# A change to a kernel

A Trainium2 kernel in raw Bass. Each change is traced through the code before it is run; then its result is given, and at the end why.

## The reference

~~~python
import numpy as np
import jax
import jax.numpy as jnp
def _softmax(x, axis=-1):
    return jax.nn.softmax(x, axis=axis)
def _gelu(x):
    return jax.nn.gelu(x, approximate=True)
def _silu(x):
    return jax.nn.silu(x)
def _sigmoid(x):
    return jax.nn.sigmoid(x)
def _layernorm(x, axis=-1, eps=1e-05):
    m = jnp.mean(x, axis=axis, keepdims=True)
    v = jnp.var(x, axis=axis, keepdims=True)
    return (x - m) / jnp.sqrt(v + eps)
def _scatter_add(tgt, idx, src, axis=0):
    return tgt.at[idx].add(src)
def _segment_sum(src, seg, n):
    return jax.ops.segment_sum(src, seg, n)
kernel_name = 'mk_adaln_ffn_d1_seqx_r4_2280d0'
def setup_inputs(seed: int=0):
    np.random.seed(seed)
    _w = jnp.asarray
    def _rec_inputs():
        import jax
        import jax.numpy as jnp
        _rk = jax.random.key(seed)
        x = 8.748e-05 + 1 * jax.random.normal(jax.random.fold_in(_rk, 1), (64, 64, 512), jnp.float32)
        _lenS = 64 - jax.random.randint(jax.random.fold_in(_rk, 7), (64,), 0, max(1, 64 // 4) + 1, jnp.int32)
        _lenS2 = 64 - jax.random.randint(jax.random.fold_in(_rk, 8), (64,), 0, max(1, 64 // 4) + 1, jnp.int32)
        cond_2048 = -9.80646e-05 + 1.00041 * jax.random.normal(jax.random.fold_in(_rk, 11), (64, 512), jnp.float32)
        return (x, cond_2048)
    x, cond_2048 = _rec_inputs()
    def _L0_cond_setup():
        import jax, jax.numpy as jnp
        import numpy as np
        DT = 0.01
        EPSILON = 0.08
        ALPHA = 0.7
        BETA = 0.8
        CLAMP = 20.0
        B, T, N = (64, 128, 512)
        def _derivative(q, p, drive, coupling, bias):
            i_couple = jnp.tanh(q) @ coupling.T
            dq = q - q ** 3 / 3.0 - p + drive + i_couple + bias
            dp = EPSILON * (q + ALPHA - BETA * p)
            return (dq, dp)
        def _rk4_step(q, p, drive, coupling, bias):
            dq1, dp1 = _derivative(q, p, drive, coupling, bias)
            dq2, dp2 = _derivative(q + 0.5 * DT * dq1, p + 0.5 * DT * dp1, drive, coupling, bias)
            dq3, dp3 = _derivative(q + 0.5 * DT * dq2, p + 0.5 * DT * dp2, drive, coupling, bias)
            dq4, dp4 = _derivative(q + DT * dq3, p + DT * dp3, drive, coupling, bias)
            q_next = q + DT / 6.0 * (dq1 + 2 * dq2 + 2 * dq3 + dq4)
            p_next = p + DT / 6.0 * (dp1 + 2 * dp2 + 2 * dp3 + dp4)
            q_next = jnp.clip(q_next, -CLAMP, CLAMP)
            p_next = jnp.clip(p_next, -CLAMP, CLAMP)
            return (q_next, p_next)
        key = jax.random.key(seed)
        k1, k2, k3, k4 = jax.random.split(key, 4)
        return {'q0': jax.random.normal(k1, (B, N), dtype=jnp.float32), 'p0': jax.random.normal(k2, (B, N), dtype=jnp.float32), 'input_drive_seq': jax.random.normal(k3, (B, T, N), dtype=jnp.float32), 'coupling': jax.random.normal(k4, (N, N), dtype=jnp.float32) * 0.01, 'bias': jnp.zeros((N,), dtype=jnp.float32)}
    _L0_cond_all = _L0_cond_setup()
    _L0_cond_in = {k: v for k, v in _L0_cond_all.items() if k in ('coupling', 'bias')}
    del _L0_cond_all
    def _L0_ffn_setup():
        import jax, jax.numpy as jnp
        import numpy as np
        TOPK = 2
        N_EXPERTS = 8
        ROUTE_SCALE = 1.0
        key = jax.random.key(seed)
        ks = jax.random.split(key, 7)
        B, T, C = (4, 512, 512)
        H = 352
        HS = 704
        E = N_EXPERTS
        s = 0.02
        return {'x': jax.random.normal(ks[0], (B, T, C), jnp.float32), 'gate_w': jax.random.normal(ks[1], (E, C), jnp.float32) * s, 'gate_bias': jnp.zeros((E,), jnp.float32), 'shared_gw': jax.random.normal(ks[2], (2 * HS, C), jnp.float32) * s, 'shared_dw': jax.random.normal(ks[3], (C, HS), jnp.float32) * s, 'up_w': jax.random.normal(ks[4], (E, 2 * H, C), jnp.float32) * s, 'down_w': jax.random.normal(ks[5], (E, C, H), jnp.float32) * s}
    _L0_ffn_all = _L0_ffn_setup()
    _L0_ffn_in = {k: v for k, v in _L0_ffn_all.items() if k in ('gate_w', 'gate_bias', 'shared_gw', 'shared_dw', 'up_w', 'down_w')}
    del _L0_ffn_all
    return {'x': x, 'cond_2048': cond_2048, 'L0_cond_coupling': _L0_cond_in['coupling'], 'L0_cond_bias': _L0_cond_in['bias'], 'L0_ffn_gate_w': _L0_ffn_in['gate_w'], 'L0_ffn_gate_bias': _L0_ffn_in['gate_bias'], 'L0_ffn_shared_gw': _L0_ffn_in['shared_gw'], 'L0_ffn_shared_dw': _L0_ffn_in['shared_dw'], 'L0_ffn_up_w': _L0_ffn_in['up_w'], 'L0_ffn_down_w': _L0_ffn_in['down_w']}
def reference(x, cond_2048, L0_cond_coupling, L0_cond_bias, L0_ffn_gate_w, L0_ffn_gate_bias, L0_ffn_shared_gw, L0_ffn_shared_dw, L0_ffn_up_w, L0_ffn_down_w):
    import jax
    import jax.numpy as jnp
    def _L0_cond_ref(q0, p0, input_drive_seq, coupling, bias):
        import jax, jax.numpy as jnp
        import numpy as np
        DT = 0.01
        EPSILON = 0.08
        ALPHA = 0.7
        BETA = 0.8
        CLAMP = 20.0
        B, T, N = (64, 128, 512)
        def _derivative(q, p, drive, coupling, bias):
            i_couple = jnp.tanh(q) @ coupling.T
            dq = q - q ** 3 / 3.0 - p + drive + i_couple + bias
            dp = EPSILON * (q + ALPHA - BETA * p)
            return (dq, dp)
        def _rk4_step(q, p, drive, coupling, bias):
            dq1, dp1 = _derivative(q, p, drive, coupling, bias)
            dq2, dp2 = _derivative(q + 0.5 * DT * dq1, p + 0.5 * DT * dp1, drive, coupling, bias)
            dq3, dp3 = _derivative(q + 0.5 * DT * dq2, p + 0.5 * DT * dp2, drive, coupling, bias)
            dq4, dp4 = _derivative(q + DT * dq3, p + DT * dp3, drive, coupling, bias)
            q_next = q + DT / 6.0 * (dq1 + 2 * dq2 + 2 * dq3 + dq4)
            p_next = p + DT / 6.0 * (dp1 + 2 * dp2 + 2 * dp3 + dp4)
            q_next = jnp.clip(q_next, -CLAMP, CLAMP)
            p_next = jnp.clip(p_next, -CLAMP, CLAMP)
            return (q_next, p_next)
        drive_tbn = jnp.swapaxes(input_drive_seq, 0, 1)
        def scan_fn(carry, drive):
            q, p = carry
            q, p = _rk4_step(q, p, drive, coupling, bias)
            return ((q, p), q)
        (_, _), q_trace_tbn = jax.lax.scan(scan_fn, (q0, p0), drive_tbn)
        return jnp.swapaxes(q_trace_tbn, 0, 1)
    def _L0_ffn_ref(x, gate_w, gate_bias, shared_gw, shared_dw, up_w, down_w):
        import jax, jax.numpy as jnp
        import numpy as np
        TOPK = 2
        N_EXPERTS = 8
        ROUTE_SCALE = 1.0
        B, T, C = x.shape
        xf = x.reshape(-1, C)
        yg = xf @ shared_gw.T
        y, g = jnp.split(yg, 2, axis=-1)
        shared = jax.nn.silu(g) * y @ shared_dw.T
        scores = jax.nn.sigmoid(xf @ gate_w.T)
        _, topk_idx = jax.lax.top_k(scores + gate_bias, TOPK)
        w = jnp.take_along_axis(scores, topk_idx, axis=-1)
        w = w / jnp.sum(w, axis=-1, keepdims=True) * ROUTE_SCALE
        out = jnp.zeros_like(xf)
        for e in range(N_EXPERTS):
            we = jnp.sum(jnp.where(topk_idx == e, w, 0.0), axis=-1)
            gu = xf @ up_w[e].T
            g_e, u_e = jnp.split(gu, 2, axis=-1)
            h = jax.nn.silu(g_e) * u_e
            out = out + h @ down_w[e].T * we[:, None]
        return (shared + out).reshape(B, T, C)
    x = x + _L0_ffn_ref(_L0_cond_ref(cond_2048, cond_2048, x, L0_cond_coupling, L0_cond_bias), L0_ffn_gate_w, L0_ffn_gate_bias, L0_ffn_shared_gw, L0_ffn_shared_dw, L0_ffn_up_w, L0_ffn_down_w)
    return x
_drawn_inputs = setup_inputs
def setup_inputs(seed=0):
    import zlib
    import numpy as np
    out = dict(_drawn_inputs(seed))
    spreads = {'L0_cond_bias': (0.0, 0.8), 'L0_ffn_gate_bias': (0.0, 0.452)}
    factors = {'L0_cond_coupling': 8.0,
     'L0_ffn_gate_w': 3.994,
     'L0_ffn_up_w': 2.968,
     'L0_ffn_down_w': 3.002}
    for name, (base, spread) in spreads.items():
        noise = np.random.default_rng([zlib.crc32(name.encode()), seed]).standard_normal(out[name].shape)
        drawn = base * np.exp(spread * noise) if base else spread * noise
        out[name] = jnp.asarray(drawn.astype(out[name].dtype))
    for name, factor in factors.items():
        out[name] = (out[name] * factor).astype(out[name].dtype)
    return out
~~~

## The kernel

This version passes the check below. Parts that the changes do not touch are left out, as marked.

~~~python
from contextlib import ExitStack
import numpy as np
import concourse.bass as bass
from concourse import mybir
F32 = mybir.dt.float32
F16 = mybir.dt.float16
I32 = mybir.dt.int32
ACT = mybir.ActivationFunctionType
ALU = mybir.AluOpType
AXIS = mybir.AxisListType
P = 128
B, T, N = 64, 64, 512
NC = N // P
E = 8
H = 352
TOKENS = B * T
TILES = TOKENS // P
# ... lines 18 to 21 left out
HK = [(k, min(P, H - k)) for k in range(0, H, P)]
# ... lines 23 to 25 left out
SW = 2.0 ** 8
SX = 2.0 ** 11
ST = 2.0 ** 15
SH = 2.0 ** 4
ROW = N + 1 + E
IOW = 16 * -(-ROW // 16)
REGION = TOKENS + P
NO_ROWS = E * REGION
TAGS = 4
SLOTS = (TOKENS * 2 + E * (P - 1)) // P + 1
# ... lines 36 to 88 left out
def route_of(tile):
    if tile == TILES:
# ... lines 91 to 97 left out
for n in range(TILES + 1):
    ready = full_tiles(FIRST_OF[listed_groups(n)])
    X_AT.append(2 if n >= XFIRST_TILE and ready >= X0[n] + (3 if n == TILES else 2) else 0)
    X0.append(X0[n] + X_AT[n])
XTILE = X_AT.index(2)
assert all(X_AT[XTILE:])
XFIRST = X0[TILES + 1]
JOBS0 = [0, 0]
JOB_OF = []
for n in range(1, TILES + 1):
# ... lines 108 to 113 stand in the diff
        self.jobs0 = JOBS0[tile] if jobs is None else jobs
        self.x0 = X0[tile] if xjobs is None else xjobs
    def tiles(self, per, off=0, local=0):
        return per * (self.tile + off) + local
    def jobs(self, j):
        return self.jobs0 + j
    def xjobs(self, x, per=1, local=0):
        return per * (self.x0 + x) + local
ENDING = Pos(TILES)
def tail_pos(it):
    return Pos(TILES + 1, JOBS0[TILES + 1] + 2 * it, XFIRST + 2 * it)
NTAIL = (SLOTS - XFIRST) // 2
assert SLOTS % 2 == 0
def build(nc, drive, cond, rows, coupling, bias, gate, gate_bias, up, down, out, xs):
    with ExitStack() as ctx:
        def sb(name, shape, dt=F32):
            return ctx.enter_context(nc.sbuf_tensor(name, shape, dt))
        def pb(name, shape, dt=F32):
            return ctx.enter_context(nc.psum_tensor(name, shape, dt))
        arena = sb("arena", [P, (E + 2) * W16 + AHEAD], F16)
        w = arena[:, 0:(E + 2) * W16].rearrange("p (e c) -> p e c", c=W16)
        late = [arena[:, (E + 2) * W16 + i * 2 * N:(E + 2) * W16 + (i + 1) * 2 * N] for i in range(3)]
        cw = sb("cw", [P, 2, NC, N], F16)
        gw = sb("gw", [P, 2, NC, E], F16)
        gb = sb("gb", [P, E])
        bias_sb = sb("bias_sb", [P, NC])
        q = [sb(f"q{i}", [P, NC, B]) for i in range(3)]
        p = [sb(f"p{i}", [P, NC, B]) for i in range(3)]
        q, p = q + [q[2]], p + [p[2]]
        base = sb("base", [P, NC, B])
        vel = sb("vel", [P, NC, B])
        ref = sb("ref", [P, NC, B])
# ... lines 146 to 152 stand in the diff
        x_t = [late[i].rearrange("p (c t) -> p c t", t=P) for i in range(2)]
        y = [late[2].bitcast(F32), sb("y1", [P, N])]
        ident = sb("ident", [P, P])
        upper = sb("upper", [P, P], F16)
        ones = sb("ones", [P, P], F16)
        desc = sb("desc", [P, E])
        r = {k: sb("r_" + k, [P, GM * E]) for k in "sc z zt lo key o1 o2".split()}
        chosen = sb("chosen", [P, GM * E], F16)
        fresh, upto, first_at, away, here = (sb(k, [P, E]) for k in "fresh upto first_at away here".split())
        unit = sb("unit", [P, E])
        steps_of = sb("steps_of", [P, GM])
        best, which, part = (sb(k, [P, GM]) for k in "best which part".split())
        count = sb("count", [P, E])
        rem = sb("rem", [P, E])
        code = sb("code", [P, E])
        eidx = sb("eidx", [P, E])
        cols = sb("cols", [P, 6 + TAGS])
        slots_of, filled = (cols[:, c:c + 1] for c in range(2))
        lst, lv = cols[:, 2:4], cols[:, 4:6]
# ... lines 172 to 178 stand in the diff
        ps_u = pb("ps_u", [P, 512])
        ps_t = pb("ps_t", [P, len(HK), P])
# ... lines 181 to 186 stand in the diff
        names = ("blank cond_in consts_in consts set_up zeroed bias_rdy "
                 "w_up0 w_up1 w_up2 w_up3 w_up4 w_up5 w_up6 w_up7 w_up8 w_up9 "
                 "w_down0 w_down1 w_down2 w_down3 w_down4 w_down5 w_down6 w_down7 w_down8 w_down9 "
                 "w_in0 w_in1 w_in2 w_in3 w_in4 w_hi w_lo w_scaled w_lo_pool "
# ... lines 191 to 197 stand in the diff
        s = {n: ctx.enter_context(nc.semaphore(n)) for n in names}
        first_buf = [half.bitcast(F32) for half in late]
        def all_sent(eng, groups):
# ... lines 201 to 230 left out
        def piece_hi(eng, n):
# ... lines 232 to 235 left out
            if k == NC:
                eng.wait_ge(s[f"w_down{e}"], 16 * len(HK))
            split_until(eng, max(n - 2, 0))
            eng.activation(hi, raw, ACT.Copy, scale=SW).then_inc(s["w_hi"], 1)
        def piece_scaled(eng, n):
            raw, _, _ = piece(n)
            eng.activation(raw, raw, ACT.Copy, scale=SW).then_inc(s["w_scaled"], 1)
        def piece_lo(eng, n):
            raw, hi, lo = piece(n)
            if BY_POOL[n]:
                eng.wait_ge(s["w_scaled"], sum(BY_POOL[:n + 1]))
                eng.tensor_tensor(lo, raw, hi, ALU.subtract).then_inc(s["w_lo_pool"], 1)
# ... lines 248 to 254 stand in the diff
        @block.sync
        def _(sp):
            sp.dma_start(q[0][:], cond).then_inc(s["cond_in"], 16)
            for n, (src, cols, _, _) in enumerate(first_pieces):
                sp.dma_start(first_buf[n][:, 0:cols], src).then_inc(s[f"w_in{n}"], 16)
            sp.dma_start(bias_sb[:], bias).then_inc(s["consts_in"], 16)
            sp.dma_start(gb[:], gate_bias.rearrange("(a n) -> a n", a=1).to_broadcast([P, E])).then_inc(s["consts_in"], 16)
            for t in range(STEPS):
                sp.dma_start(drv[t][:], drive[t]).then_inc(s[f"drv_in{t}"], 16)
            for e in range(2):
                up_load(sp, e)
                down_load(sp, e)
            sp.wait_ge(s["zeroed"], 1)
            sp.dma_start(out[TOKENS:TOKENS + P, :], res[:]).then_inc(s["blank"], 16)
            sp.wait_ge(s["set_up"], 1)
            sp.dma_start(xs[NO_ROWS:NO_ROWS + P, :], io[:, 0, 0, 0:ROW]).then_inc(s["stored"], 16)
            def drive_in(pos, st):
                t = pos.tiles(STEPS, 0, st + STEPS)
                sp.wait_ge(s["qsum"], pos.tiles(3 * STEPS, 0, 3 * st + 2))
                sp.dma_start(drv[st][:], drive[t]).then_inc(s[f"drv_in{st}"], 16)
            def expert_rows_in(pos, x, row):
                slot = pos.xjobs(x)
                if slot >= 2:
                    sp.wait_ge(s["up_mm"], JOB_OF[slot - 2] + 1)
                sp.dma_start_transpose(x_t[slot % 2][:], xs[bass.ds(row, P), 0:N].bitcast(F16)).then_inc(
                    s[f"x_t_in{slot % 2}"], 16)
            def expert_tags_in(pos, x, row, e):
                slot = pos.xjobs(x)
# ... lines 283 to 289 stand in the diff
            def rows_of_state(pos):
                g = group_of(pos.tile - 1)
                j = pos.tile - 1 - FIRST_OF[g]
                sp.wait_ge(s["qp_rdy"], pos.tiles(STEPS))
                if g >= 2 and j == 0:
                    sp.wait_ge(s[f"sent1{g % 2}"], 16 * sum(GROUPS[g % 2:g:2]))
                    sp.wait_ge(s[f"sent2{g % 2}"], 16 * sum(GROUPS[g % 2:g:2]))
                sp.dma_start_transpose(io[:, g % 2, j, 0:N].bitcast(F16).rearrange("p (c n) -> p c n", n=P),
                                       qp[:].rearrange("p a k t -> p (a k t)")).then_inc(s["rows_rdy"], 16)
            def listed(pos, x0, x1, off, most):
                at, n = pos.xjobs(x0, 1, off), x1 - x0
                _, found = nc.values_load_multi_w_load_instructions(
                    todo[0:1, at:at + n],
                    engines=[mybir.EngineType.SP], min_val=0, max_val=most)
                return dict(zip(range(x0, x1), found))
            def rows_of(pos, x0, x1):
# ... lines 306 to 311 stand in the diff
                sp.dma_start(res[:], rows[r0:r0 + P, :]).then_inc(s["res_in"], 16)
            def result_out(pos):
                r0 = pos.tiles(P, -1)
# ... lines 315 to 320 stand in the diff
                    listed_now = listed_groups(pos.tile)
                    sp.wait_ge(s["todo_rdy"], listed_now)
                    row = rows_of(pos, 0, 3 if last else 2)
                    all_sent(sp, listed_now)
                    expert_rows_in(pos, 0, row[0])
                    e = experts_of(pos, 0, 3 if last else 2)
                for i in range(GS):
                    if pos.tiles(GS, 0, i) in LOAD_AT:
                        e, is_up = LOAD_AT[pos.tiles(GS, 0, i)]
# ... lines 330 to 335 stand in the diff
                        expert_rows_in(pos, 1, row[1])
                        expert_tags_in(pos, 0, row[0], e[0])
                    if ffn and i == 6:
# ... lines 339 to 341 left out
                    if experts and i == 7:
                        expert_tags_in(pos, 1, row[1], e[1])
                    if last and i == 6:
                        all_sent(sp, len(GROUPS))
                        sp.dma_start(io[:, 0, 0, 0:ROW], xs[NO_ROWS:NO_ROWS + P, :]).then_inc(s["fill_in"], 16)
                    if last and i == 7:
                        expert_rows_in(pos, 2, row[2])
                return (row[2], e[2]) if last else None
            for n in range(TILES):
                if n == 1:
                    sp.wait_ge(s["blank"], 16)
                if n == XTILE:
# ... lines 354 to 361 stand in the diff
            sp.wait_ge(s["todo_rdy"], len(GROUPS) + 1)
            for it in range(1, NTAIL):
                pos = tail_pos(it)
                row = rows_of(pos, -1, 2)
                expert_rows_in(pos, 0, row[0])
                e = experts_of(pos, -1, 1)
                expert_tags_in(pos, -1, row[-1], e[-1])
                expert_rows_in(pos, 1, row[1])
                expert_tags_in(pos, 0, row[0], e[0])
            end = Pos(0, xjobs=SLOTS)
            expert_tags_in(end, -1, rows_of(end, -1, 0)[-1], experts_of(end, -1, 0)[-1])
            sp.wait_ge(s["y_free"], 16 * SLOTS)
        @block.gpsimd
        def _(pool):
            tt = pool.tensor_tensor
# ... lines 377 to 392 left out
            for t in (rem[:], filled, lst[:, 1:2]):
                pool.memset(t, 0.0)
# ... lines 395 to 400 stand in the diff
            pool.tensor_copy(part[:], idx[:, 0, 0]).then_inc(s["consts"], 1)
            pool.wait_ge(s["consts"], 3)
            pool.tensor_scalar(io[:, 0, 0, N:N + 1].bitcast(I32), part[:, 0:1], float(TOKENS), None, ALU.add).then_inc(s["set_up"], 1)
            def stage(pos, i):
# ... lines 405 to 407 left out
                if k == 0:
                    pool.wait_ge(s["d_rdy"], t + 1)
                    tt(ref[:], q[0][:], drv[st][:], ALU.add).then_inc(s["ref_rdy"], 1)
                p_ready(pool, pos, i)
                tt(vel[:], q[k][:], p[k][:], ALU.subtract).then_inc(s["v_rdy"], 1)
# ... lines 413 to 415 left out
                if k == 3:
                    tt(p[1][:], p[1][:], p[3][:], ALU.add).then_inc(s["psum3a"], 1)
                    pool.wait_ge(s["psum3a"], t + 1)
                    tt(p[1][:], p[1][:], p[0][:], ALU.subtract).then_inc(s["psum3"], 1)
                else:
                    pool.wait_ge(s["w_rdy"], g + 1)
                    tt(p[k + 1][:], p[0][:], vel[:], ALU.add).then_inc(s["p_rdy"], 1)
                if k == 1:
                    pool.wait_ge(s["half_base"], g + 1)
                    pool.wait_ge(s["ref_rdy"], t + 1)
                    tt(ref[:], ref[:], drv[st][:], ALU.add).then_inc(s["ref2_rdy"], 1)
                    tt(drv[st][:], drv[st][:], q[0][:], ALU.subtract).then_inc(s["z_rdy"], 1)
            def send_rows(g, j):
# ... lines 429 to 432 left out
                for a in range(2):
                    pool.indirect_dma_start(
                        out=xs[:, :], out_offset=bass.IndirectOffsetOnAxis(ap=idx[:, g % 2, a, j:j + 1], axis=0),
                        in_=io[:, g % 2, j, 0:ROW], in_offset=None).then_inc(s[f"sent{a + 1}{g % 2}"], 16)
            def fill_up(experts):
                for e in experts:
                    pool.indirect_dma_start(
                        out=xs[:, :], out_offset=bass.IndirectOffsetOnAxis(ap=fill_idx[:, e:e + 1], axis=0),
                        in_=io[:, 0, 0, 0:ROW], in_offset=None).then_inc(s["filled_up"], 16)
            def add_result(pos, x):
                if pos.x0 + x > 0:
                    pool.wait_ge(s["y_free"], pos.xjobs(x, 16, 0))
# ... lines 445 to 451 stand in the diff
                    if chain:
                        stage(pos, i)
# ... lines 454 to 456 left out
                    if before and i == 0:
                        pool.wait_ge(s["stored"], pos.tiles(16))
                        add_result(pos, -2)
                    if before and i == 2:
# ... lines 461 to 469 left out
            for n in range(TILES + 1):
                tile_part(Pos(n), n < TILES, n > 0 and X_AT[n - 1] > 0)
            pos = tail_pos(0)
            pool.wait_ge(s["stored"], 16 * (TILES + 1))
# ... lines 474 to 482 left out
        def _(act):
            def tanh_of(pos, i):
# ... lines 485 to 493 left out
                act.activation(th[:, 0], tanh, ACT.Copy, scale=ST).then_inc(s["th_rdy"], 1)
                if i % STAGES == 0:
                    act.wait_ge(s["q_rdy"], g + 1)
                act.activation(cube, src[:], ACT.Square, scale=3.0 ** -0.5).then_inc(s["sq_rdy"], 1)
            def velocity(pos, i):
                g, k = pos.tiles(GS, 0, i), i % STAGES
                act.wait_ge(s["v_rdy"], g + 1)
                act.activation(vel[:], vel[:], ACT.Copy, scale=STEP[k] * EPS * BETA).then_inc(s["w_rdy"], 1)
            def third(pos, st):
                act.wait_ge(s["z_rdy"], pos.tiles(STEPS, 0, st + 1))
                act.activation(drv[st][:], drv[st][:], ACT.Copy, scale=1.0 / 3.0).then_inc(s["third_rdy"], 1)
            tanh_of(Pos(0), 0)
            for n, (_, cols, hi, _) in enumerate(first_pieces):
# ... lines 507 to 516 stand in the diff
                m = GROUPS[g] * E
                act.wait_ge(s["lg_mm"], pos.tiles(1))
                act.activation(r["z"][:, 0:m], ps_l[:, 0:m], ACT.Copy, scale=1.0 / (SW * SX))
                act.activation(r["zt"][:, 0:m], ps_l[:, 0:m], ACT.Silu, scale=1.0 / (SW * SX))
                act.activation(r["sc"][:, 0:m], ps_l[:, 0:m], ACT.Tanh, scale=0.5 / (SW * SX)).then_inc(s["sc_rdy"], 1)
            def weighted(pos, x, j):
                act.wait_ge(s["y_mm"], pos.jobs(j) + 1)
                slot = pos.xjobs(x)
                act.wait_ge(s[f"tag_in{slot % TAGS}"], 32 * (slot // TAGS + 1))
                if slot >= 2:
                    act.wait_ge(s["y_free"], 16 * (slot - 1))
                act.activation(y[slot % 2][:], ps_y[:], ACT.Identity, scale=ws[slot % TAGS]).then_inc(s["y_rdy"], 1)
            def tile_part(pos, chain, ffn, experts, before):
# ... lines 530 to 545 stand in the diff
                        piece_hi(act, n)
                    if chain:
                        tanh_of(pos, i + 1)
# ... lines 549 to 553 left out
                        if i % STAGES == STAGES - 1:
                            st = i // STAGES
                            if ffn and st == 0:
# ... lines 557 to 562 stand in the diff
                        weighted(pos, -1, -1)
                    if experts and i == 7:
                        weighted(pos, 0, 2)
            def tail_part(pos):
# ... lines 567 to 579 stand in the diff
        @block.vector
        def _(dve):
            stt, tt = dve.scalar_tensor_tensor, dve.tensor_tensor
            dve.memset(ps_t[:], 0.0)
            dve.wait_ge(s["cond_in"], 16)
            dve.tensor_scalar(p[0][:], q[0][:], BETA, -ALPHA, ALU.mult, ALU.add).then_inc(s["p0_rdy"], 1)
            dve.tensor_scalar(q[0][:], q[0][:], 1.0, None, ALU.mult).then_inc(s["q_rdy"], 1)
            dve.wait_ge(s["consts_in"], 32)
            dve.tensor_scalar(bias_sb[:], bias_sb[:], -ALPHA / BETA, DT / 2, ALU.add, ALU.mult).then_inc(s["bias_rdy"], 1)
            dve.wait_ge(s["sq_rdy"], 1)
            stt(th[:, 1], tanh, ST, th[:, 0], ALU.mult, ALU.subtract).then_inc(s["tl_rdy"], 1)
            for n, (_, cols, hi, lo) in enumerate(first_pieces):
                dve.wait_ge(s["w_hi"], n + 1)
                stt(lo, first_buf[n][:, 0:cols], SW, hi, ALU.mult, ALU.subtract).then_inc(s["w_lo"], 1)
# ... lines 594 to 596 left out
            def drive_of(pos, st):
                dve.wait_ge(s[f"drv_in{st}"], pos.tiles(16, 0, 16))
                stt(drv[st][:], drv[st][:], DT / 2, bias_sb[:].rearrange("p (c o) -> p c o", o=1).to_broadcast([P, NC, B]),
                    ALU.mult, ALU.add).then_inc(s["d_rdy"], 1)
            def base_of(pos, i, ffn):
                k, st = i % STAGES, i // STAGES
                g, t = pos.tiles(GS, 0, i), pos.tiles(STEPS, 0, st)
                if k == 3:
                    dve.wait_ge(s["qsum"], 3 * t + 2)
                    stt(q[1][:], q[3][:], 1.0 / 3.0, q[1][:], ALU.mult, ALU.add).then_inc(s["qsum"], 1)
                dve.wait_ge(s["sq_rdy"], g + 1)
                stt(cube, cube, 1.0, q[k][:], ALU.subtract, ALU.mult).then_inc(s["cubic_rdy"], 1)
# ... lines 609 to 626 left out
                stt(base[:], p[k][:], -STEP[k] / BETA, cube, ALU.mult, ALU.add).then_inc(s["base_rdy"], 1)
                if k == 2:
                    stt(q[1][:], q[2][:], 2.0, q[1][:], ALU.mult, ALU.add).then_inc(s["qsum"], 1)
            def next_state(pos, i):
# ... lines 631 to 637 left out
                if k == 3:
                    stt(base[:], ps_rk[:], STEP[k] / (SW * ST), base[:], ALU.mult, ALU.add).then_inc(s["next_raw"], 1)
                    dve.wait_ge(s["next_raw"], t + 1)
                    dve.tensor_scalar(q[0][:], base[:], -CLAMP, CLAMP, ALU.max, ALU.min).then_inc(s["q_rdy"], 1)
                else:
                    stt(q[k + 1][:], ps_rk[:], STEP[k] / (SW * ST), base[:], ALU.mult, ALU.add).then_inc(s["q_rdy"], 1)
            def sums(pos, i):
                k, st = i % STAGES, i // STAGES
                g, t = pos.tiles(GS, 0, i), pos.tiles(STEPS, 0, st)
                if k == 1:
                    dve.wait_ge(s["p_rdy"], pos.tiles(3 * STEPS, 0, 3 * st + 2))
                    stt(p[1][:], p[2][:], 2.0, p[1][:], ALU.mult, ALU.add).then_inc(s["psum1"], 1)
                if k == 2:
                    dve.wait_ge(s["third_rdy"], t + 1)
                    stt(q[1][:], q[1][:], 1.0 / 3.0, drv[st][:], ALU.mult, ALU.add).then_inc(s["qsum"], 1)
                if k == 3:
                    dve.wait_ge(s["psum3"], t + 1)
                    dve.wait_ge(s["w_rdy"], g + 1)
                    stt(p[1][:], p[1][:], 1.0 / 3.0, vel[:], ALU.mult, ALU.add).then_inc(s["psum4"], 1)
# ... lines 657 to 659 left out
            def tanh_rest(pos, i):
                dve.wait_ge(s["sq_rdy"], pos.tiles(GS, 0, i + 2))
                stt(th[:, 1], tanh, ST, th[:, 0], ALU.mult, ALU.subtract).then_inc(s["tl_rdy"], 1)
            def state_rest(pos, st, off=0):
                cols = slice(st * B, (st + 1) * B)
                dve.wait_ge(s["qh_rdy"], pos.tiles(STEPS, off, st + 1))
                stt(qp[:, 1, :, cols], q[0][:], SX, qp[:, 0, :, cols], ALU.mult, ALU.subtract).then_inc(s["qp_rdy"], 1)
# ... lines 667 to 670 left out
            def routing(g, numbers, skipped=0):
# ... lines 672 to 681 left out
                for n in numbers:
                    if n > skipped:
                        dve.wait_ge(s["route"], g * NROUTE + n - skipped)
                    if n == 0:
                        dve.wait_ge(s["sc_rdy"], g + 1)
# ... lines 687 to 759 left out
                    if n == 37:
                        ins = stt(here[:], away[:], 0.0, here[:], ALU.is_ge, ALU.mult)
                    if n == 38:
                        ins = stt(away[:], away[:], float(P), code[:], ALU.mult, ALU.add)
                    if n == 39:
                        ins = tt(away[:], away[:], here[:], ALU.mult)
                    if n == 40:
                        dve.tensor_reduce(lv[:, 0:1], away[:], AXIS.X, ALU.add)
                        ins = tt(here[:], here[:], eidx[:], ALU.mult)
                    if n == 41:
                        ins = dve.tensor_reduce(lv[:, 1:2], here[:], AXIS.X, ALU.add)
                    if n == 42:
                        ins = tt(filled, filled, upto[:, E - 1:E], ALU.add)
                    if n == 43:
                        ins = stt(code[:], fresh[:], float(P), code[:], ALU.mult, ALU.add)
                    ins.then_inc(s["route"], 1)
                    if n == NROUTE - 1:
                        tt(lst, lst, lv, ALU.add).then_inc(s["list_rdy"], 1)
            def list_out(nth):
                dve.wait_ge(s["list_mm"], nth)
# ... lines 780 to 787 stand in the diff
                dve.wait_ge(s["y_mm"], pos.jobs(1) + 1)
                dve.wait_ge(s["res_in"], pos.tiles(16))
                stt(res[:], ps_y[:], 1.0 / (SW * SH), res[:], ALU.mult, ALU.add).then_inc(s["res_rdy"], 1)
            def tile_part(pos, chain, ffn, experts, before, more):
                g, table = route_of(pos.tile) or (0, ROUTE_LAST)
                routed = route_of(pos.tile) is not None
                for i in range(GS):
                    if chain:
                        base_of(pos, i, ffn)
# ... lines 797 to 803 left out
                    if ffn and i == 3 or experts and i == 7:
                        hidden(pos, i // 2)
                    if routed:
# ... lines 807 to 812 stand in the diff
                        routing(g, table[i][3])
                    if chain:
                        sums(pos, i)
# ... lines 816 to 818 left out
                            drive_of(next_tile(pos), 0)
                    if ffn and i == 1 or experts and i == 5:
                        hidden(pos, i // 2)
# ... lines 822 to 833 stand in the diff
                        routing(g, table[i][4])
                    if not chain and i == 5:
                        dve.tensor_scalar(fill_idx[:], count[:], slots_of, None, ALU.add).then_inc(s["fill_rdy"], 1)
            def tail_part(pos, flush=False):
                for x in range(2):
                    if flush and x == 1:
# ... lines 840 to 846 stand in the diff
                if n == 1:
                    dve.wait_ge(s["stored"], 16)
                tile_part(Pos(n), n < TILES, n > 0, X_AT[n] > 0,
# ... lines 850 to 856 stand in the diff
            tail_part(pos, True)
            for it in range(1, NTAIL):
                tail_part(tail_pos(it))
        @block.tensor
        def _(pe):
            mm = pe.matmul
            def chain_of(pos, i):
# ... lines 864 to 870 left out
                for o in range(NC):
                    for k in range(NC):
                        last = mm(ps_rk[:, o], cw[:, 0, k, o * P:(o + 1) * P], th[:, 1, k], start=False,
                                  stop=o == k == NC - 1)
                last.then_inc(s["rk_mm"], 1)
            PAIRS = ((0, 0), (0, 1), (1, 0))
            def router(pos):
                at = (pos.tile - 1 - FIRST_OF[group_of(pos.tile - 1)]) * E
                pe.wait_ge(s["qp_rdy"], pos.tiles(STEPS))
                for k in range(NC):
                    for a, b in PAIRS:
                        last = mm(ps_l[:, at:at + E], qp[:, a, k], gw[:, b, k], start=k == 0 and a == b,
                                  stop=k == NC - 1 and a == 1)
                last.then_inc(s["lg_mm"], 1)
            def up_of(pos, j, x, weights):
                for k in range(NC):
                    for a, b in PAIRS:
                        for half, ps in enumerate((ps_g, ps_u)):
                            last = mm(ps[:, 0:H], x[:, a, k], weights(P, b, (2 * k + half) * H, H),
                                      start=k == 0 and a == b, stop=k == NC - 1 and a == 1)
                last.then_inc(s["up_mm"], 1)
            def turn_of(pos, j):
                pe.wait_ge(s["h_rdy"], pos.jobs(j) + 1)
                for k, (h0, hn) in enumerate(HK):
# ... lines 895 to 901 stand in the diff
                                  start=first and k == 0 and a == b, stop=final and k == len(HK) - 1 and a == 1)
                last.then_inc(s["y_mm"], 1)
            def w_at(b, c):
                if c < UP:
                    k, at = divmod(c, 2 * H)
                    return PIECE_AT[k] + b * 2 * H + at
                return PIECE_AT[NC + (c - UP) // N] + b * N
            def shared(a):
                return lambda pp, b, c, n: w[0:pp, a, w_at(b, c):w_at(b, c) + n]
            def expert(e):
                return lambda pp, b, c, n: w[0:pp, 2:][0:pp, bass.ds(e, 1), w_at(b, c):w_at(b, c) + n].rearrange("p o c -> p (o c)")
            def expert_up(pos, x, j, e):
                slot = pos.xjobs(x)
                pe.wait_ge(s[f"x_t_in{slot % 2}"], 16 * (slot // 2 + 1))
                up_of(pos, j, x_t[slot % 2][:].rearrange("p (a b) c -> p a b c", a=2), expert(e))
            def ranks(g):
# ... lines 918 to 922 left out
                for j in range(m):
                    last = mm(ps_n[:, TOTAL:TOTAL + E], ones[:], chosen[:, j * E:(j + 1) * E], start=j == 0, stop=j == m - 1)
                last.then_inc(s["rank_mm"], 1)
            def list_row(nth):
                pe.wait_ge(s["list_rdy"], nth)
                for c in range(2):
                    last = mm(ps_n[0:1, LIST + c * SLOTS:LIST + (c + 1) * SLOTS], lst[:, c:c + 1], ident[:, 0:SLOTS],
                              start=True, stop=True)
                last.then_inc(s["list_mm"], 1)
            def experts_of(pos, x0, x1=2):
                at, n = pos.xjobs(x0, 1, SLOTS), x1 - x0
# ... lines 934 to 937 left out
            def tile_part(pos, chain, ffn, experts, before, last=False):
                for i in range(GS):
                    if chain:
                        chain_of(pos, i)
                    if ffn and i == 0:
# ... lines 943 to 947 left out
                        up_of(pos, 0, qp, shared(0))
                        if experts:
                            e = experts_of(pos, -1 if before else 0, 3 if last else 2)
                    if ffn and i == 1:
# ... lines 952 to 958 stand in the diff
                        up_of(pos, 1, qp, shared(1))
                    if ffn and i == 3:
                        if before:
                            pe.wait_ge(s["y_rdy"], pos.xjobs(0))
# ... lines 963 to 969 stand in the diff
                        expert_up(pos, 0, 2, e[0])
                    if ffn and i == 5:
# ... lines 972 to 985 stand in the diff
                        ranks(group_of(pos.tile - 1))
                    if last and i == 7:
                        list_row(group_of(pos.tile - 1) + 1)
                return e if last else None
            def tail_part(pos, e):
                for x in range(2):
                    expert_up(pos, x, x, e[x])
                    pe.wait_ge(s["y_rdy"], pos.xjobs(x - 1))
                    down_of(pos, x - 1, expert(e[x - 1]))
                    turn_of(pos, x)
            pe.wait_ge(s["set_up"], 1)
            for n in range(TILES):
                if n == 0:
                    pe.wait_ge(s["w_lo"], NC)
                if n == XTILE:
# ... lines 1001 to 1008 left out
            pe.wait_ge(s["y_rdy"], pos.xjobs(-1))
# ... lines 1010 to 1013 left out
            pe.wait_ge(s["y_rdy"], pos.xjobs(0))
# ... lines 1015 to 1024 left out
def kernel(x, cond_2048, L0_cond_coupling, L0_cond_bias, L0_ffn_gate_w, L0_ffn_gate_bias, L0_ffn_shared_gw,
# ... lines 1026 to 1035 left out
    for i in range(2):
        half = slice(i * H, (i + 1) * H)
# ... lines 1038 to 1053 left out
    xs = nc.dram_tensor("expert_rows", (NO_ROWS + P, ROW), F32, kind="Internal").ap()
# ... lines 1055 to 1057 left out
~~~

## The check

Each version is built for the chip and then run in the instruction-level simulator with its race detector on. The run must end, and the outputs must be finite and agree with the reference within bounds. A version can fail by a data race, a semaphore race, a deadlock, NaN or inf, wrong values, a read of memory that it has not written, or a refusal by the build. The simulator fills memory that was never written with NaN and refuses most reads of bytes that still belong to an earlier tile. The race detector takes semaphore waits and drains, with what follows from them, as order. Queue order serves between TensorE's matmuls and transposes, except in the row-tile case below; on another engine it does not order a compute instruction's write after an earlier compute instruction's read, whatever the distance. It also counts as data races, when nothing orders them, two engines on one PSUM bank and 32-partition quadrant, reads included; two matmuls from different row tiles of one tiling mode into one bank and quadrant; and two Pool instructions in which different Q7 cores both read or both write the same 16 partitions, the cores being counted from each operand's start partition. A wait on an engine's compute instruction covers its earlier compute instructions. Most reads of SBUF or PSUM bytes last written under another tensor's name are refused, padding included.

## Change 1, to the kernel above

~~~diff
--- before.py
+++ after.py
@@ -108,6 +108,8 @@
     JOB_OF += [JOBS0[n] + 2 + x for x in range(X_AT[n])]
     JOBS0.append(JOBS0[n] + 2 + X_AT[n])
 JOB_OF += [JOBS0[TILES + 1] + x for x in range(SLOTS - XFIRST)]
+TURNED = JOBS0[TILES + 1]
+assert TURNED % 2 == 0
 class Pos:
     def __init__(self, tile, jobs=None, xjobs=None):
         self.tile = tile
@@ -146,7 +148,9 @@
         th = sb("th", [P, 2, NC, B], F16)
         drv = [sb(f"drv{i}", [P, NC, B]) for i in range(STEPS)]
         qp = sb("qp", [P, 2, NC, P], F16)
-        hid = sb("hid", [P, H])
+        halves = [sb(f"halves{i}", [P, 2, len(HK) * P], F16) for i in range(2)]
+        gate_out = [half[:].rearrange("p a h -> p (a h)")[:, 0:2 * H].bitcast(F32) for half in halves]
+        hid = gate_out[0]
         ht = sb("ht", [P, 2, len(HK), P], F16)
         io = sb("io", [P, 2, GM, IOW])
         res = sb("res", [P, N])
@@ -172,7 +176,8 @@
         idx = sb("idx", [P, 2, 2, GM], I32)
         fill_idx = r["o1"][:, 0:E].bitcast(I32)
         todo = sb("todo", [1, 2 * SLOTS], I32)
-        tok = [sb(f"tok{i}", [P, 1], I32) for i in range(TAGS)]
+        toks = sb("toks", [P, TAGS], I32)
+        tok = [toks[:, i:i + 1] for i in range(TAGS)]
         ws = [cols[:, 6 + i:7 + i] for i in range(TAGS)]
         ps_rk = pb("ps_rk", [P, NC, B])
         ps_g = pb("ps_g", [P, 512])
@@ -181,6 +186,7 @@
         ps_y = pb("ps_y", [P, N])
         ps_l = pb("ps_l", [P, 512])
         ps_n = pb("ps_n", [P, 512])
+        prod = ps_t[:].rearrange("p k t -> p (k t)")[:, 0:H]
         tanh_bank = pb("tanh", [P, 2, NC, B])
         tanh, cube = tanh_bank[:, 0], tanh_bank[:, 1]
         RANK, TOTAL, LIST = 0, GM * E, GM * E + E
@@ -191,7 +197,7 @@
                  "tanh_rdy th_rdy tl_rdy sq_rdy rk_mm cubic_rdy base_rdy next_raw q_rdy "
                  "v_rdy w_rdy p_rdy p0_rdy half_base ref_rdy ref2_rdy z_rdy third_rdy drv_in0 drv_in1 d_rdy "
                  "qsum psum1 psum3 psum3a psum4 qh_rdy qp_rdy "
-                 "up_mm sg_rdy h_rdy ht_mm hth_rdy hts_rdy y_mm lg_mm sc_rdy route "
+                 "up_mm sg_rdy h_rdy ht_in ht_mm hth_rdy hts_rdy y_mm lg_mm sc_rdy route "
                  "chosen_rdy rank_mm idx_rdy list_rdy list_mm todo_rdy "
                  "rows_rdy tags_rdy sending sent10 sent11 sent20 sent21 stored res_in res_rdy "
                  "x_t_in0 x_t_in1 tag_in0 tag_in1 tag_in2 tag_in3 y_rdy y_free fill_rdy fill_in filled_up").split()
@@ -248,7 +254,7 @@
                 return
             eng.wait_ge(s["w_hi"], FIRST + n + 1)
             eng.scalar_tensor_tensor(lo, raw, SW, hi, ALU.mult, ALU.subtract).then_inc(s["w_lo"], 1)
-        first_buf = first_buf + [qp[:].rearrange("p a b c -> p (a b c)").bitcast(F32), hid[:]]
+        first_buf = first_buf + [qp[:].rearrange("p a b c -> p (a b c)").bitcast(F32), hid]
         first_pieces = [(coupling[:, k, :], N, cw[:, 0, k, :], cw[:, 1, k, :]) for k in range(NC)]
         first_pieces.append((gate, NC * E, gw[:, 0].rearrange("p a b -> p (a b)"), gw[:, 1].rearrange("p a b -> p (a b)")))
         block = ctx.enter_context(nc.Block())
@@ -283,7 +289,7 @@
                 if slot >= TAGS:
                     sp.wait_ge(s["y_free"], 16 * (slot - TAGS + 1))
                 tag_in = s[f"tag_in{slot % TAGS}"]
-                sp.dma_start(tok[slot % TAGS][:].bitcast(F32), xs[bass.ds(row, P), N:N + 1],
+                sp.dma_start(tok[slot % TAGS].bitcast(F32), xs[bass.ds(row, P), N:N + 1],
                              allow_slow_non_contiguous=True).then_inc(tag_in, 16)
                 sp.dma_start(ws[slot % TAGS], xs[bass.ds(row, P), bass.ds(e + (N + 1), 1)],
                              allow_slow_non_contiguous=True).then_inc(tag_in, 16)
@@ -306,6 +312,13 @@
                 return listed(pos, x0, x1, 0, NO_ROWS)
             def experts_of(pos, x0, x1):
                 return listed(pos, x0, x1, SLOTS, E - 1)
+            def halves_turned(pos, j):
+                n = pos.jobs(j)
+                sp.wait_ge(s["hts_rdy"], n + 1)
+                if n:
+                    sp.wait_ge(s["y_mm"], n)
+                sp.dma_start_transpose(ht[:].rearrange("p a k t -> p (a k) t"),
+                                       halves[n % 2][:].rearrange("p a h -> p (a h)")).then_inc(s["ht_in"], 16)
             def residual_in(pos):
                 r0 = pos.tiles(P, -1)
                 sp.wait_ge(s["stored"], pos.tiles(16))
@@ -315,6 +328,8 @@
                 sp.wait_ge(s["res_rdy"], pos.tiles(1))
                 sp.dma_start(out[r0:r0 + P, :], res[:]).then_inc(s["stored"], 16)
             def tile_part(pos, chain, ffn, experts, last=False):
+                if pos.tile > XTILE:
+                    halves_turned(pos, -1)
                 if ffn:
                     rows_of_state(pos)
                 if experts:
@@ -330,6 +345,10 @@
                         (up_load if is_up else down_load)(sp, e + 2)
                     if ffn and i == 1:
                         residual_in(pos)
+                    if ffn and i in (2, 4):
+                        halves_turned(pos, i // 2 - 1)
+                    if experts and i == 6:
+                        halves_turned(pos, 2)
                     if chain and i == 3:
                         drive_in(pos, 0)
                     if experts and i == 3:
@@ -354,8 +373,9 @@
                     split_until(sp, NP)
                 tile_part(Pos(n), n < TILES - 1, n > 0, X_AT[n] > 0)
             third_job = tile_part(ENDING, False, True, True, True)
+            pos = tail_pos(0)
+            halves_turned(pos, -1)
             sp.wait_ge(s["todo_rdy"], len(GROUPS))
-            pos = tail_pos(0)
             expert_rows_in(pos, 1, rows_of(pos, 1, 2)[1])
             expert_tags_in(pos, 0, *third_job)
             sp.wait_ge(s["filled_up"], 16 * E)
@@ -395,6 +415,8 @@
             for c in range(GM):
                 pool.memset(steps_of[:, c:c + 1], float(P * (c + 1)))
             pool.memset(unit[:], 1.0)
+            for half in halves:
+                pool.memset(half[:, 1, H:len(HK) * P], 0.0)
             pool.memset(lst[:, 0:1], float(NO_ROWS)).then_inc(s["consts"], 1)
             pool.wait_ge(s["consts"], 2)
             pool.tensor_copy(slots_of, idx[:, 0, 0, 0:1])
@@ -445,7 +467,7 @@
                 pool.wait_ge(s["y_rdy"], pos.xjobs(x, 1, 1))
                 pool.sem_inc(s["sending"], 1)
                 pool.indirect_dma_start(
-                    out=out[:, :], out_offset=bass.IndirectOffsetOnAxis(ap=tok[pos.xjobs(x) % TAGS][:, 0:1], axis=0),
+                    out=out[:, :], out_offset=bass.IndirectOffsetOnAxis(ap=tok[pos.xjobs(x) % TAGS], axis=0),
                     in_=y[pos.xjobs(x) % 2][:], in_offset=None, compute_op=ALU.add).then_inc(s["y_free"], 16)
             def tile_part(pos, chain, before):
                 for i in range(GS):
@@ -507,10 +529,19 @@
                 act.wait_ge(s[f"w_in{n}"], 16)
                 act.activation(hi, first_buf[n][:, 0:cols], ACT.Copy, scale=SW).then_inc(s["w_hi"], 1)
             def gate_of(pos, j):
-                act.wait_ge(s["up_mm"], pos.jobs(j) + 1)
-                act.activation(hid[:], ps_g[:, 0:H], ACT.Silu, scale=1.0 / (SW * SX)).then_inc(s["sg_rdy"], 1)
+                n = pos.jobs(j)
+                act.wait_ge(s["up_mm"], n + 1)
+                if pos.tile > TILES:
+                    act.wait_ge(s["ht_in"], 16 * (TURNED - 1))
+                elif n >= 2:
+                    act.wait_ge(s["ht_in"], 16 * (n - 1))
+                act.activation(hid if pos.tile > TILES else gate_out[n % 2], ps_g[:, 0:H], ACT.Silu, scale=1.0 / (SW * SX)).then_inc(s["sg_rdy"], 1)
             def hidden_lead(pos, j):
-                act.wait_ge(s["ht_mm"], pos.jobs(j) + 1)
+                n = pos.jobs(j)
+                act.wait_ge(s["h_rdy"], n + 1)
+                act.activation(halves[n % 2][:, 0, 0:H], prod, ACT.Copy).then_inc(s["hth_rdy"], 1)
+            def turned_lead(pos, j):
+                act.wait_ge(s["ht_mm"], pos.jobs(j) - TURNED + 1)
                 act.activation(ht[:, 0], ps_t[:], ACT.Copy).then_inc(s["hth_rdy"], 1)
             def scores(pos):
                 g = group_of(pos.tile - 1)
@@ -530,16 +561,12 @@
                 for i in range(GS):
                     if chain and i % STAGES:
                         velocity(pos, i)
-                    if before and i == 0:
-                        hidden_lead(pos, -1)
                     if ffn and i in (1, 3):
                         gate_of(pos, i // 2)
                     if experts and i in (5, 7):
                         gate_of(pos, i // 2)
-                    if ffn and i in (2, 4):
-                        hidden_lead(pos, i // 2 - 1)
-                    if experts and i == 6:
-                        hidden_lead(pos, 2)
+                    if ffn and i == 3 or experts and i == 7:
+                        hidden_lead(pos, i // 2)
                     if chain and i % STAGES == 0:
                         velocity(pos, i)
                     for n in HI_AT.get(pos.tiles(GS, 0, i), ()):
@@ -557,6 +584,8 @@
                                 act.wait_ge(s["rows_rdy"], pos.tiles(16))
                             act.activation(qp[:, 0, :, st * B:(st + 1) * B], q[0][:], ACT.Copy,
                                            scale=SX).then_inc(s["qh_rdy"], 1)
+                    if ffn and i == 1 or experts and i == 5:
+                        hidden_lead(pos, i // 2)
                     if pos.tile in FIRST_OF[1:] and i == 0:
                         scores(pos)
                     if before and i == 1:
@@ -567,13 +596,11 @@
                 for x in range(2):
                     gate_of(pos, x)
                     weighted(pos, x - 1, x - 1)
-                    hidden_lead(pos, x)
+                    turned_lead(pos, x)
             for n in range(TILES + 1):
                 if n == 1:
                     act.wait_ge(s["stored"], 16)
                 tile_part(Pos(n), n < TILES, n > 0, X_AT[n] > 0, n > 0 and X_AT[n - 1] > 0)
-            pos = tail_pos(0)
-            hidden_lead(pos, -1)
             for it in range(NTAIL):
                 tail_part(tail_pos(it))
             weighted(Pos(0, JOBS0[TILES + 1] + 2 * NTAIL, SLOTS), -1, -1)
@@ -780,8 +807,14 @@
                 dve.tensor_copy(todo[:], ps_n[0:1, LIST:LIST + 2 * SLOTS]).then_inc(s["todo_rdy"], 1)
             def hidden(pos, j):
                 dve.wait_ge(s["sg_rdy"], pos.jobs(j) + 1)
-                stt(hid[:], ps_u[:, 0:H], SH / (SW * SX), hid[:], ALU.mult, ALU.mult).then_inc(s["h_rdy"], 1)
+                last = pos.tile > TILES
+                stt(hid if last else prod, ps_u[:, 0:H], SH / (SW * SX), hid if last else gate_out[pos.jobs(j) % 2],
+                    ALU.mult, ALU.mult).then_inc(s["h_rdy"], 1)
             def hidden_rest(pos, j):
+                n = pos.jobs(j)
+                dve.wait_ge(s["hth_rdy"], n + 1)
+                tt(halves[n % 2][:, 1, 0:H], prod, halves[n % 2][:, 0, 0:H], ALU.subtract).then_inc(s["hts_rdy"], 1)
+            def turned_rest(pos, j):
                 dve.wait_ge(s["hth_rdy"], pos.jobs(j) + 1)
                 tt(ht[:, 1], ps_t[:], ht[:, 0], ALU.subtract).then_inc(s["hts_rdy"], 1)
             def shared_out(pos):
@@ -807,6 +840,8 @@
                         routing(g, table[i][2])
                     if ffn and i == 6:
                         shared_out(pos)
+                    if ffn and i == 2 or experts and i == 6:
+                        hidden_rest(pos, i // 2 - 1)
                     if chain:
                         next_state(pos, i)
                     if routed:
@@ -822,12 +857,8 @@
                     for n in LO_AT.get(pos.tiles(GS, 0, i), ()):
                         if not BY_POOL[n]:
                             piece_lo(dve, n)
-                    if before and i == 0:
-                        hidden_rest(pos, -1)
-                    if ffn and i in (2, 4):
-                        hidden_rest(pos, i // 2 - 1)
-                    if experts and i == 6:
-                        hidden_rest(pos, 2)
+                    if ffn and i == 3 or experts and i == 7:
+                        hidden_rest(pos, i // 2)
                     if chain:
                         tanh_rest(pos, i)
                     if routed:
@@ -840,7 +871,7 @@
                         dve.wait_ge(s[f"x_t_in{(XFIRST + 1) % 2}"], 16 * ((XFIRST + 1) // 2 + 1))
                         list_out(len(GROUPS) + 1)
                     hidden(pos, x)
-                    hidden_rest(pos, x)
+                    turned_rest(pos, x)
             dve.wait_ge(s["set_up"], 1)
             drive_of(Pos(0), 0)
             for n in range(TILES + 1):
@@ -850,7 +881,6 @@
                           n > 0 and X_AT[n - 1] > 0, n < TILES - 1)
             list_out(len(GROUPS))
             pos = tail_pos(0)
-            hidden_rest(pos, -1)
             dve.wait_ge(s["todo_rdy"], len(GROUPS))
             dve.tensor_scalar(fresh[:], rem[:], 0.5, None, ALU.is_ge).then_inc(s["route"], 1)
             routing(len(GROUPS), range(ENTER, NROUTE), ENTER - 1)
@@ -895,7 +925,11 @@
                     last = pe.transpose(ps_t[0:hn, k], hid[:, h0:h0 + hn], ident[:])
                 last.then_inc(s["ht_mm"], 1)
             def down_of(pos, j, weights, first=True, final=True):
-                pe.wait_ge(s["hts_rdy"], pos.jobs(j) + 1)
+                n = pos.jobs(j)
+                if n < TURNED:
+                    pe.wait_ge(s["ht_in"], 16 * (n + 1))
+                else:
+                    pe.wait_ge(s["hts_rdy"], n + 1)
                 for k, (_, hn) in enumerate(HK):
                     for a, b in PAIRS:
                         last = mm(ps_y[:], ht[0:hn, a, k], weights(hn, b, UP + k * N, N),
@@ -952,7 +986,6 @@
                         if before:
                             pe.wait_ge(s["y_rdy"], pos.xjobs(-1))
                             down_of(pos, -1, expert(e[-1]))
-                        turn_of(pos, 0)
                     if ffn and i == 2:
                         if pos.tile == 1:
                             split_until(pe, PER + NC)
@@ -963,7 +996,6 @@
                         if pos.tile == 1:
                             split_until(pe, PER)
                         down_of(pos, 0, shared(0), final=False)
-                        turn_of(pos, 1)
                     if last and i == 3:
                         ranks(group_of(pos.tile - 1))
                     if experts and i == 4:
@@ -972,14 +1004,11 @@
                         if pos.tile == 1:
                             split_until(pe, 2 * PER)
                         down_of(pos, 1, shared(1), first=False)
-                    if experts and i == 5:
-                        turn_of(pos, 2)
                     if experts and i == 6:
                         expert_up(pos, 1, 3, e[1])
                     if experts and i == 7:
                         pe.wait_ge(s["res_rdy"], pos.tiles(1))
                         down_of(pos, 2, expert(e[0]))
-                        turn_of(pos, 3)
                     if chain and i == 6 and pos.tile - 1 in FIRST_OF[1:]:
                         list_row(group_of(pos.tile - 2) + 1)
                     if chain and i == 7 and pos.tile in FIRST_OF[1:]:
~~~

### Trace

1. Hunks in order.
- Globals: `TURNED = JOBS0[TILES + 1]`, the first tail job, asserted even.
- SBUF: `hid` becomes an fp32 view of `halves[0]`. Two `halves` of [128, 2, 384] fp16 are added, with `gate_out` as their fp32 views.
- `toks` replaces the four `tok` tensors. `prod` is a view of `ps_t`. Semaphore `ht_in` is new.
- `first_buf` takes the new `hid`, and the `tok` uses drop `[:]`.
- SP: `halves_turned` transposes `halves` into `ht`; calls are placed at the tile start, at i = 2, 4, 6 and before the tail.
- Pool: the padding of the second half is memset; the indirect DMA takes `tok[...]`.
- ACT: `gate_of` waits on `ht_in`; `hidden_lead` writes the high half; `turned_lead` keeps the old form for the tail; the call places move.
- DVE: `hidden` writes `prod`; `hidden_rest` writes the low half; `turned_rest` is for the tail.
- PE: `down_of` waits on `ht_in` below `TURNED`; four `turn_of` calls leave `tile_part`.

2. Are the views and operands legal? A half holds 768 fp16, which is 1536 bytes. `gate_out` takes the first 704 fp16 as 352 fp32, so it covers row 0 with its padding and row 1 up to 320. The memset covers row 1 from 352 to 384, which `gate_out` never reaches. `hidden_rest` fills row 1 up to 352. Every byte that the transpose reads is thus written under the name of `halves`. Row 0's padding holds fp32 fragments, which land in `ht[96:128, 0, 2]`; `down_of` reads `ht[0:hn, a, k]` with hn = 96 there, so they are unused.

3. PSUM operands: `hidden` has one PSUM input, `ps_u`, and writes fp32 `prod`; `hidden_rest` has one PSUM input, `prod`. The Trainium skill's PSUM page permits 4-byte VectorE writes and at most one PSUM tensor input, so both are legal. `prod` is 352 fp32, inside one bank. The transpose is 2-byte, from SP, into SBUF, with 128 partitions, as its DMA page asks.

4. Semaphore counts. For n = 0: `halves_turned` waits `hts_rdy` >= 1, and the DMA takes `ht_in` to 16; `down_of` waits 16. For n = 1: it also waits `y_mm` >= 1, which follows `down_of(0)`, so `ht` is free and only one transpose is in flight. For n = 2: `gate_of` waits `ht_in` >= 16, so the transpose of job 0 has left `halves[0]`. At the end n = `TURNED` - 1, and tail `gate_of` waits 16 * (TURNED - 1), which covers job `TURNED` - 2, the last user of `halves[0]`, where `hid` lies. These counts close.

5. Could it deadlock? In a chain tile SP at i = 2 needs DVE's `hidden_rest(0)` at i = 2, which needs ACT's `hidden_lead(0)` at i = 1, which needs DVE's `hidden(0)` at i = 1. PE's `down_of(0)` comes at i = 3. The last job of a tile is turned at the next tile's start, before `down_of(pos, -1)` at i = 1. No cycle is found in the printed lines.

6. The removed block: `turn_of` begins with `pe.wait_ge(s["h_rdy"], pos.jobs(j) + 1)`. That wait also told PE that ACT had read `ps_g` and DVE had read `ps_u`, before the next `up_of` wrote those two banks. `up_of` contains no wait. Which wait replaces it?

7. Chain tile, middle trip. PE at i = 2 runs `chain_of(pos, 2)` before `up_of(pos, 1, ...)`. It reads `th[:, 1, k]`, written by DVE's `tanh_rest(pos, 1)`, which stands after `hidden(pos, 0)` in DVE's i = 1. Its waits are left out, but the read of `th` needs that result, and a wait on `tl_rdy` covers DVE's earlier `hidden(0)`, which itself waited `sg_rdy` from ACT's read of `ps_g`. The same chain covers `expert_up` at i = 4 (after `hidden(1)` at i = 3) and at i = 6 (after `hidden(2)` at i = 5). In chain tiles the suspicion closes.

8. Last trip, `ENDING = Pos(TILES)`. SP passes False for `chain`, and ACT and DVE use `n < TILES`, also False; PE's call is left out but the chain has no step there to compute. With `chain` False, `chain_of` vanishes. PE's lines are then:
- i = 0: `up_of(pos, 0, qp, shared(0))`.
- i = 1: `pe.wait_ge(s["y_rdy"], pos.xjobs(-1))`, then `down_of(pos, -1, ...)`.
- i = 2: `split_until` only if the tile is 1, then `up_of(pos, 1, qp, shared(1))`.
Does either wait at i = 1 cover job 0's readers? `y_rdy` >= x0 - 1 is met by `weighted` of slot x0 - 2, issued by ACT in the previous tile at i = 7. `ht_in` in `down_of(-1)` is met by the transpose of the previous tile's last job, which follows that job's `hts_rdy`. Both precede `gate_of(pos, 0)` and `hidden(pos, 0)`.

9. So PE's `start=True` matmuls of job 1 write `ps_g` and `ps_u` with nothing after ACT's `act.activation(..., ps_g[:, 0:H], ACT.Silu, ...)` and DVE's `stt(prod, ps_u[:, 0:H], ...)` of job 0. Those readers wait for `up_mm` of job 0, DVE's through `sg_rdy`. The access is unordered, on the same bank and quadrants; the PSUM page says the hardware neither arbitrates nor stalls there.

10. Does the same tile repeat it? `expert_up(pos, 0, 2, e[0])` at i = 4 follows `down_of(0)`, whose `ht_in` covers only job 0; job 1's readers have no printed order there, though `ranks` at i = 3 may hold waits in left-out lines. `prod` is also read by `hidden_rest(n)` and rewritten by `hidden(n + 1)` on DVE; in chain tiles `q_rdy` from `next_state` through ACT's `sq_rdy` gives the order, while in ENDING routing waits, left out in part, could.

11. In the tail `turn_of` remains, with its `h_rdy` wait, and `turned_lead` counts `ht_mm` from `pos.jobs(j) - TURNED + 1`, matching one increment per tail job. These counts close.

12. Weighing: operands, counts and initialization hold, and the chain tiles are ordered through `tl_rdy`. In the ending tile the removed `h_rdy` wait leaves `up_of(1)` unordered against job 0's reads of `ps_g` and `ps_u`, independent of timing since no wait exists. The forecast is a data race on those PSUM banks, ahead of any wrong value it could cause.

Verdict before the run: it fails with a data race (chance of passing: 5 in 100).

### Result

The version produced NaN or inf.

~~~text
NonfiniteError: halves0 has 69 nan elements, 0.0701904296875%
~~~

## Trying a fix

The message names 69 NaN in `halves0`; 69 / (128 * 768) is its 0.0702%. `gate_out` is contiguous, so fp32 elements 176 to 191 fill fp16 columns 352 to 383, row 0's padding. `hidden_lead` writes only `[:, 0, 0:H]` and the new memset only row 1's padding. `halves_turned` then reads fp32 low half-words as fp16: 128 * 16 words, about 1 in 32 with an all-ones exponent, near 64. The `gate_out` line sets it off; `down_of` ignoring them does not help. The padding needs finite values after `hidden` read the gate. `hidden_lead` already waits `h_rdy`, and `ps_t` columns 352 to 383 are zeroed, so copying 384 columns suffices. Orders lost with `turn_of` are also restored: `up_of` behind `h_rdy`, `prod` behind `hts_rdy`.

~~~diff
--- before.py
+++ after.py
@@ -540,5 +540,5 @@
                 n = pos.jobs(j)
                 act.wait_ge(s["h_rdy"], n + 1)
-                act.activation(halves[n % 2][:, 0, 0:H], prod, ACT.Copy).then_inc(s["hth_rdy"], 1)
+                act.activation(halves[n % 2][:, 0], ps_t[:].rearrange("p k t -> p (k t)"), ACT.Copy).then_inc(s["hth_rdy"], 1)
             def turned_lead(pos, j):
                 act.wait_ge(s["ht_mm"], pos.jobs(j) - TURNED + 1)
@@ -807,4 +807,6 @@
                 dve.tensor_copy(todo[:], ps_n[0:1, LIST:LIST + 2 * SLOTS]).then_inc(s["todo_rdy"], 1)
             def hidden(pos, j):
+                if pos.jobs(j):
+                    dve.wait_ge(s["hts_rdy"], pos.jobs(j))
                 dve.wait_ge(s["sg_rdy"], pos.jobs(j) + 1)
                 last = pos.tile > TILES
@@ -914,4 +916,6 @@
                 last.then_inc(s["lg_mm"], 1)
             def up_of(pos, j, x, weights):
+                if pos.jobs(j):
+                    pe.wait_ge(s["h_rdy"], pos.jobs(j))
                 for k in range(NC):
                     for a, b in PAIRS:
~~~

The wide copy replaces every fp32 fragment with zero before the transpose, and row 1 keeps its memset. The wait for `h_rdy` gives the ending tile the order that step 9 missed; the wait for `hts_rdy` orders the rewrite of `prod` after its last read. Each counts the previous job, whose instruction stands earlier in every printed path, so a deadlock is unlikely. The residual risk is another order once supplied by `turn_of`, or a left-out line in the ending tile or tail. Chance of passing: 77 in 100.

The patched version passed the check.

The run confirms that the copied zeros end the NaN; which waits were needed it does not show, and no chip ran it. The zeros replace the fragments themselves, but by the code no result used these, so that part of the patch answers only the check. The `h_rdy` wait puts each `up_of` behind the previous job's reads. In the ending tile that matters for more than job 1: the printed lines show no such order for the two `expert_up` calls at i = 4 and i = 6 either, though the one at i = 4 may have had it from the left-out lines of `ranks`. "Orders lost with `turn_of`" is false for `prod`, which the change introduced; in chain tiles step 10's order makes the `hts_rdy` wait surplus.

## Why change 1 failed

The first rule is the check's: in most reads, no NaN in the dtype of the read, used or not. By the code, these reach only `ht[96:128, 0, 2]`, which `down_of` never reads, so that failure is the checker's objection only. Before the change, PE transposed `hid` as fp32 and `ht` was filled from `ps_t`, so no fp32 bytes were read as fp16.

The lost `h_rdy` wait falls under the PSUM page's rule: two engines may not access one bank and quadrant at once.

The trace in hindsight. Step 2 stopped short: "Row 0's padding holds fp32 fragments, which land in `ht[96:128, 0, 2]` ... so they are unused." The quoted sentence is true; what went wrong is that the trace took it to settle the matter, as if unused values could not fail the check. Step 12 then dropped the point with "initialization hold", and so forecast another kind of failure than the one reported.

Steps 8 and 9 named a second fault: in the ending tile `up_of` of job 1 had lost the `h_rdy` wait. The printed code supports it, and the message neither confirms nor denies it. The patched version does not have it: `up_of` waits `h_rdy` >= `pos.jobs(j)`, and `hidden` itself waits for `sg_rdy`. Unlike the NaN padding, such a collision could by the PSUM page give wrong data on a chip; not run.

To carry over. When a buffer is written under one dtype and later read under another, check that every element of that read, padding included, holds bits that are finite in the dtype of the read. Leftover fp32 low halves, if their bits are near random, decode as fp16 NaN about once in 32, even where no result uses them.
